# A change to a kernel

A Trainium2 kernel in Tile for eight cores. Each change is traced through the code before it is run; then its result is given, and at the end why.

## The inputs

From the reference program:

~~~python
kernel_name = 'mk_xattn_ffn_d2_seqx_r8_6b52ad'
~~~

The reference program's inputs, by name, type and shape, before any split over the cores:

~~~text
x: bfloat16 [8, 128, 512]
ctx_4096: bfloat16 [8, 128, 512]
L0_xattn_Wt: bfloat16 [128, 128]
L0_xattn_Wp: bfloat16 [128, 128]
L0_xattn_Wg: bfloat16 [128, 128]
L0_xattn_Wz: bfloat16 [128, 16]
L0_xattn_gn_w: bfloat16 [128]
L0_xattn_gn_b: bfloat16 [128]
L0_ffn_weight_q: bfloat16 [512, 512]
L0_ffn_fp8_scales: bfloat16 [2048]
L0_ffn_bias: bfloat16 [512]
L1_xattn_Wq: bfloat16 [1536, 512]
L1_xattn_Wk: bfloat16 [384, 512]
L1_xattn_Wv: bfloat16 [384, 512]
L1_xattn_Wo: bfloat16 [512, 1536]
L1_ffn_kernel: bfloat16 [512, 512]
L1_ffn_bias: bfloat16 [512]
~~~

## The kernel

This version passes the check below. Lines that stand in the diff are not repeated here, as marked.

~~~python
# ... lines 1 to 14 stand in the diff
def kernel(tc, ins, outs):
    nc = tc.nc
    V, A, G, T, S = nc.vector, nc.scalar, nc.gpsimd, nc.tensor, nc.sync
    out = outs[0]
    with (
        tc.sbuf_pool(name="w", bufs=1) as wp,
# ... lines 21 to 313 stand in the diff
~~~

## The check

Each version is built for the chip and then run in the instruction-level simulator with its race detector on. The run must end, and the outputs must be finite and agree with the reference within bounds. A version can fail by a data race, a semaphore race, a deadlock, NaN or inf, wrong values, a read of memory that it has not written, or a refusal by the build. The simulator fills memory that was never written with NaN and refuses most reads of bytes that still belong to an earlier tile. Tile gives a tile its slot at its first write; tiles of one tag take their slots in the order in which the code first writes them, while other ready work may be reordered; a deadlock over slots is found when the kernel is built.

## Change 1, to the kernel above

~~~diff
--- before.py
+++ after.py
@@ -1,14 +1,16 @@
 import math
-import numpy as np
 import concourse.bass as bass
 import concourse.tile as tile
 from concourse import mybir
 BF = mybir.dt.bfloat16
+F16 = mybir.dt.float16
 F32 = mybir.dt.float32
 ALU = mybir.AluOpType
 ACT = mybir.ActivationFunctionType
 AX = mybir.AxisListType
+ET = mybir.EngineType
 MAGIC = 12582912.0
+HB = 1536.0
 def input_shard_spec():
     m = ("core_a", "core_b", "hbm")
     return {"x": (m, None, None), "ctx_4096": (m, None, None)}
@@ -21,293 +23,472 @@
         tc.sbuf_pool(name="wk", bufs=2) as sp,
         tc.psum_pool(name="pt", bufs=2) as ptp,
         tc.psum_pool(name="pm", bufs=2) as pmp,
-        tc.psum_pool(name="pa", bufs=2) as pap,
+        tc.psum_pool(name="pa", bufs=1) as pap,
+        tc.psum_pool(name="pw", bufs=1) as pwp,
         tc.psum_pool(name="ps", bufs=2) as psp,
+        tc.manual_schedule(engines={ET.PE, ET.DVE, ET.Activation, ET.Pool, ET.SP}),
     ):
-        xs = wp.tile([128, 512], BF, name="xs")
-        cs = wp.tile([128, 512], BF, name="cs")
+        def sb(shape, dt, name):
+            return wp.tile(shape, dt, name=name)
+        def col(name, n=1):
+            return wp.tile([128, n], F32, name=name)
+        nc.scalar.preload_act_table_set("natural_log_exp_and_others")
+        cs = sb([128, 512], BF, "cs")
+        xs = sb([128, 512], BF, "xs")
+        w0 = {n: sb([128, 128], BF, "n" + n) for n in ("Wp", "Wg", "Wt")}
+        wz = sb([128, 16], BF, "wz")
+        gnw = sb([128, 1], BF, "gnw")
+        gnb = sb([128, 1], BF, "gnb")
+        wqn = sb([128, 4, 512], BF, "wqn")
+        fsc = sb([128, 4, 4], BF, "fsc")
+        b0 = sb([128, 512], BF, "b0")
+        b1 = sb([128, 512], BF, "b1")
+        wkn = sb([128, 3, 512], BF, "wkn")
+        wvn = sb([128, 3, 512], BF, "wvn")
+        wqq = sb([128, 12, 512], BF, "wqq")
+        won = sb([128, 4, 1536], BF, "won")
+        kn = sb([128, 4, 512], BF, "kn")
+        S.dma_start(out=cs[:], in_=ins["ctx_4096"][0])
+        A.dma_start(out=wz[:], in_=ins["L0_xattn_Wz"][:, :])
         S.dma_start(out=xs[:], in_=ins["x"][0])
-        A.dma_start(out=cs[:], in_=ins["ctx_4096"][0])
-        w0 = {}
-        for n in ("Wp", "Wg", "Wt"):
-            w0[n] = wp.tile([128, 128], BF, name="n" + n)
-            S.dma_start(out=w0[n][:], in_=ins["L0_xattn_" + n][:, :])
-        wz = wp.tile([128, 16], BF, name="wz")
-        A.dma_start(out=wz[:], in_=ins["L0_xattn_Wz"][:, :])
-        gnw = wp.tile([128, 1], BF, name="gnw")
-        gnb = wp.tile([128, 1], BF, name="gnb")
-        A.dma_start(out=gnw[:], in_=ins["L0_xattn_gn_w"][:].rearrange("(p o) -> p o", o=1))
-        A.dma_start(out=gnb[:], in_=ins["L0_xattn_gn_b"][:].rearrange("(p o) -> p o", o=1))
-        wqn = wp.tile([128, 4, 512], BF, name="wqn")
+        A.dma_start(out=w0["Wt"][:], in_=ins["L0_xattn_Wt"][:, :])
+        A.dma_start(out=w0["Wg"][:], in_=ins["L0_xattn_Wg"][:, :])
         S.dma_start(out=wqn[:], in_=ins["L0_ffn_weight_q"][:, :].rearrange("(b p) k -> p b k", p=128))
-        fsc = wp.tile([128, 4, 4], BF, name="fsc")
-        A.dma_start(out=fsc[:], in_=ins["L0_ffn_fp8_scales"][:].rearrange("(b p k) -> p b k", p=128, k=4))
-        b0 = wp.tile([128, 512], BF, name="b0")
-        A.dma_start(out=b0[:], in_=ins["L0_ffn_bias"][:].rearrange("(o n) -> o n", o=1).to_broadcast([128, 512]))
-        wkn = wp.tile([128, 3, 512], BF, name="wkn")
+        A.dma_start(out=w0["Wp"][:], in_=ins["L0_xattn_Wp"][:, :])
         S.dma_start(out=wkn[:], in_=ins["L1_xattn_Wk"][:, :].rearrange("(b p) k -> p b k", p=128))
-        wvn = wp.tile([128, 3, 512], BF, name="wvn")
         S.dma_start(out=wvn[:], in_=ins["L1_xattn_Wv"][:, :].rearrange("(b p) k -> p b k", p=128))
-        wqq = wp.tile([128, 12, 512], BF, name="wqq")
-        S.dma_start(out=wqq[:], in_=ins["L1_xattn_Wq"][:, :].rearrange("(b p) k -> p b k", p=128))
-        won = wp.tile([128, 4, 1536], BF, name="won")
-        S.dma_start(out=won[:], in_=ins["L1_xattn_Wo"][:, :].rearrange("(b p) k -> p b k", p=128))
-        kn = wp.tile([128, 4, 512], BF, name="kn")
+        for j in range(3):
+            S.dma_start(out=wqq[:, j * 4:j * 4 + 4, :],
+                        in_=ins["L1_xattn_Wq"][j * 512:j * 512 + 512, :].rearrange("(b p) k -> p b k", p=128))
         S.dma_start(out=kn[:], in_=ins["L1_ffn_kernel"][:, :].rearrange("(b p) f -> p b f", p=128))
-        b1 = wp.tile([128, 512], BF, name="b1")
-        A.dma_start(out=b1[:], in_=ins["L1_ffn_bias"][:].rearrange("(o n) -> o n", o=1).to_broadcast([128, 512]))
-        idf = wp.tile([128, 128], F32, name="idf")
+        for j in range(2):
+            S.dma_start(out=won[:, :, j * 768:j * 768 + 768],
+                        in_=ins["L1_xattn_Wo"][:, j * 768:j * 768 + 768].rearrange("(b p) k -> p b k", p=128))
+        idf = sb([128, 128], F32, "idf")
+        gm = sb([128, 8, 16], F32, "gm")
+        idb = sb([128, 128], BF, "idb")
+        idh = sb([128, 128], F16, "idh")
+        onb = sb([128, 128], BF, "onb")
+        o512 = sb([128, 1], BF, "o512")
+        eps = col("eps")
+        vv = sb([128, 2, 4, 97], BF, "vv")
+        V.memset(eps[:], 1e-5)
+        V.memset(onb[:], 1.0)
+        V.memset(o512[:], 1.0 / 512.0)
+        V.memset(vv[:, :, :, 96:97], 1.0)
+        G.memset(gm[:], 1.0)
+        G.affine_select(out=gm[:], in_=gm[:], compare_op=ALU.is_ge, fill=0.0, base=0,
+                        pattern=[[-16, 8], [0, 16]], channel_multiplier=1)
+        G.affine_select(out=gm[:], in_=gm[:], compare_op=ALU.is_ge, fill=0.0, base=15,
+                        pattern=[[16, 8], [0, 16]], channel_multiplier=-1)
         G.memset(idf[:], 0.0)
         G.affine_select(out=idf[:], in_=idf[:], compare_op=ALU.not_equal, fill=1.0, base=0,
                         pattern=[[-1, 128]], channel_multiplier=1)
-        idb = wp.tile([128, 128], BF, name="idb")
+        G.dma_start(out=gnw[:], in_=ins["L0_xattn_gn_w"][:].rearrange("(p o) -> p o", o=1))
+        G.dma_start(out=fsc[:], in_=ins["L0_ffn_fp8_scales"][:].rearrange("(b p k) -> p b k", p=128, k=4))
+        G.dma_start(out=gnb[:], in_=ins["L0_xattn_gn_b"][:].rearrange("(p o) -> p o", o=1))
+        G.dma_start(out=b0[:], in_=ins["L0_ffn_bias"][:].rearrange("(o n) -> o n", o=1).to_broadcast([128, 512]))
+        G.dma_start(out=b1[:], in_=ins["L1_ffn_bias"][:].rearrange("(o n) -> o n", o=1).to_broadcast([128, 512]))
         V.tensor_copy(idb[:], idf[:])
-        gtab = nc.inline_tensor(np.kron(np.eye(8), np.ones((16, 16))).astype(np.float32), name="gmask")
-        gm = wp.tile([128, 128], F32, name="gm")
-        G.dma_start(gm[:], gtab[:])
-        eps = wp.tile([128, 1], F32, name="eps")
-        V.memset(eps[:], 1e-5)
-        evi = [0]
-        def evac(o, i):
-            evi[0] += 1
-            if evi[0] % 2:
-                V.tensor_copy(o, i)
-            else:
-                A.copy(o, i)
-        def transpose_to(dst, srcs):
-            for j in range(0, len(srcs), 8):
-                part = srcs[j:j + 8]
-                p = ptp.tile([128, 1024], BF, name="ptp")
-                for i, s in enumerate(part):
-                    T.transpose(p[:, i * 128:(i + 1) * 128], s, idb[:])
-                w = len(part) * 128
-                evac(dst[:, j * 128:j * 128 + w], p[:, :w])
-        def rstd_of(var, scale=None):
-            l = sp.tile([128, 1], F32, name="lnv")
-            A.activation(l[:], var, ACT.Ln, bias=eps[:])
-            r = sp.tile([128, 1], F32, name="rstd")
-            A.activation(r[:], l[:], ACT.Exp, scale=-0.5)
-            return r
-        def stats(src):
-            st = sp.tile([128, 6], F32, name="bst")
-            V.bn_stats(st[:], src)
-            mv = sp.tile([128, 2], F32, name="bmv")
-            V.bn_aggr(mv[:], st[:])
-            return mv
-        def layernorm(src, name):
-            mv = stats(src)
-            r = rstd_of(mv[:, 1:2])
-            o = sp.tile([128, 512], BF, name=name)
-            V.tensor_scalar(o[:], src, mv[:, 0:1], r[:], ALU.subtract, ALU.mult)
-            return o
-        wzb = wp.tile([128, 8, 16], BF, name="wzb")
-        V.tensor_tensor(wzb[:], gm[:].rearrange("p (g i) -> p g i", g=8),
-                        wz[:].unsqueeze(1).to_broadcast([128, 8, 16]), ALU.mult)
-        wT0 = wp.tile([128, 3, 128], BF, name="wT0")
-        transpose_to(wT0[:].rearrange("p a b -> p (a b)"),
-                     [w0["Wp"][:], w0["Wg"][:], wzb[:].rearrange("p a b -> p (a b)")])
+        V.tensor_copy(idh[:], idf[:])
+        gmf = gm[:].rearrange("p a b -> p (a b)")
+        def flat(t):
+            return t[:].rearrange("p a b -> p (a b)")
+        def tr(srcs, dt=BF):
+            p = ptp.tile([128, 1024], dt, name="ptp")
+            for i, s in enumerate(srcs):
+                T.transpose(p[:, i * 128:(i + 1) * 128], s, (idb if dt is BF else idh)[:])
+            return p
+        sc_j = sb([128, 512], BF, "scj")
+        csum = col("csum")
+        wzb = sb([128, 8, 16], BF, "wzb")
+        V.tensor_tensor(wzb[:], gm[:], wz[:].unsqueeze(1).to_broadcast([128, 8, 16]), ALU.mult)
+        A.activation(sc_j[:], cs[:], ACT.Copy, accum_out=csum[:])
+        p = tr([flat(wzb)])
+        wzT = sb([128, 128], BF, "wzT")
+        A.copy(wzT[:], p[:, :128])
         pz = pmp.tile([128, 128], F32, name="pm")
-        T.matmul(pz[:], lhsT=w0["Wt"][:], rhs=wT0[:, 2, :], start=True, stop=True)
-        uT = wp.tile([128, 128], BF, name="uT")
-        V.tensor_copy(uT[:], pz[:])
-        pu = pmp.tile([128, 512], F32, name="pm")
+        T.matmul(pz[:], lhsT=w0["Wt"][:], rhs=wzT[:], start=True, stop=True)
+        uT = sb([128, 128], BF, "uT")
+        A.copy(uT[:], pz[:])
+        pu = psp.tile([128, 512], F32, name="ps")
         T.matmul(pu[:], lhsT=uT[:], rhs=cs[:], start=True, stop=True)
-        ust = wp.tile([128, 6], F32, name="ust")
+        st = col("xst", 6)
+        mv = col("xmv", 2)
+        V.bn_stats(st[:], xs[:])
+        V.bn_aggr(mv[:], st[:])
+        lx = col("lx")
+        rx = col("rx")
+        A.activation(lx[:], mv[:, 1:2], ACT.Ln, bias=eps[:])
+        A.activation(rx[:], lx[:], ACT.Exp, scale=-0.5)
+        p = tr([w0["Wg"][:], w0["Wp"][:]])
+        wT0 = sb([128, 2, 128], BF, "wT0")
+        V.tensor_copy(flat(wT0), p[:, :256])
+        xh = sb([128, 512], BF, "xh")
+        V.tensor_scalar(xh[:], xs[:], mv[:, 0:1], rx[:], ALU.subtract, ALU.mult)
+        pgg = pmp.tile([128, 512], F32, name="pm")
+        T.matmul(pgg[:], lhsT=wT0[:, 0, :], rhs=cs[:], start=True, stop=True)
+        gsb = sb([128, 512], F32, "gsb")
+        A.copy(gsb[:], pgg[:])
+        pp = pmp.tile([128, 512], F32, name="pm")
+        T.matmul(pp[:], lhsT=wT0[:, 1, :], rhs=xh[:], start=True, stop=True)
+        ust = col("ust", 6)
+        umv = col("umv", 2)
         V.bn_stats(ust[:], pu[:])
-        umv = wp.tile([128, 2], F32, name="umv")
         V.bn_aggr(umv[:], ust[:])
-        ue = wp.tile([128, 2], F32, name="ue")
+        ue = col("ue", 2)
         V.tensor_copy(ue[:, 0:1], umv[:, 0:1])
         V.scalar_tensor_tensor(ue[:, 1:2], umv[:, 0:1], umv[:, 0:1], umv[:, 1:2], ALU.mult, ALU.add)
-        pg = pmp.tile([128, 2], F32, name="pm")
-        T.matmul(pg[:], lhsT=gm[:], rhs=ue[:], start=True, stop=True)
-        gs = wp.tile([128, 4], F32, name="gs")
-        V.tensor_scalar(gs[:, 0:2], pg[:], 1.0 / 16, None, ALU.mult)
-        V.tensor_scalar(gs[:, 2:3], gs[:, 0:1], gs[:, 0:1], None, ALU.mult)
-        V.tensor_tensor(gs[:, 3:4], gs[:, 1:2], gs[:, 2:3], ALU.subtract)
-        uc = wp.tile([128, 512], F32, name="uc")
-        gnw32 = wp.tile([128, 2], F32, name="gnw32")
+        pg = psp.tile([128, 4], F32, name="ps")
+        T.matmul(pg[:, 0:2], lhsT=gmf, rhs=ue[:], start=True, stop=True)
+        gnw32 = col("gnw32", 4)
         V.tensor_copy(gnw32[:, 0:1], gnw[:])
         V.tensor_copy(gnw32[:, 1:2], gnb[:])
-        V.tensor_scalar(uc[:], pu[:], gs[:, 0:1], gnw32[:, 0:1], ALU.subtract, ALU.mult)
-        base = wp.tile([128, 512], F32, name="base")
-        V.scalar_tensor_tensor(base[:], cs[:], gnw32[:, 1:2], xs[:], ALU.add, ALU.add)
-        pgg = pmp.tile([128, 512], F32, name="pm")
-        T.matmul(pgg[:], lhsT=wT0[:, 1, :], rhs=cs[:], start=True, stop=True)
-        gsb = wp.tile([128, 512], F32, name="gsb")
-        A.copy(gsb[:], pgg[:])
-        xh = layernorm(xs[:], "xh")
-        pp = pmp.tile([128, 512], F32, name="pm")
-        T.matmul(pp[:], lhsT=wT0[:, 0, :], rhs=xh[:], start=True, stop=True)
-        junk = sp.tile([128, 512], F32, name="junk")
-        arow = sp.tile([128, 1], F32, name="arow")
+        V.scalar_tensor_tensor(gnw32[:, 2:3], umv[:, 0:1], -1.0, gnw32[:, 0:1], ALU.mult, ALU.mult)
+        uc = sb([128, 512], F32, "uc")
+        V.tensor_scalar(uc[:], pu[:], gnw32[:, 0:1], gnw32[:, 2:3], ALU.mult, ALU.add)
+        ucb = sb([128, 512], BF, "ucb")
+        A.activation(ucb[:], pu[:], ACT.Identity, scale=gnw32[:, 0:1], bias=gnw32[:, 2:3])
+        junk = sb([128, 512], BF, "junk")
+        arow = col("arow")
         V.scalar_tensor_tensor(junk[:], pp[:], 1.0, gsb[:], ALU.mult, ALU.mult, accum_out=arow[:])
         pa_ = pmp.tile([128, 1], F32, name="pm")
-        T.matmul(pa_[:], lhsT=gm[:], rhs=arow[:], start=True, stop=True)
-        att = sp.tile([128, 1], F32, name="att")
-        V.tensor_copy(att[:], pa_[:])
-        av = sp.tile([128, 1], F32, name="av")
-        V.scalar_tensor_tensor(av[:], att[:], att[:], gs[:, 3:4], ALU.mult, ALU.mult)
-        ar = rstd_of(av[:])
-        al = sp.tile([128, 1], F32, name="al")
-        V.tensor_tensor(al[:], ar[:], att[:], ALU.mult)
-        x1 = wp.tile([128, 512], F32, name="x1")
-        V.scalar_tensor_tensor(x1[:], uc[:], al[:], base[:], ALU.mult, ALU.add)
-        wd = wp.tile([128, 16, 128], BF, name="wd")
-        V.tensor_tensor(wd[:], wqn[:].rearrange("p b (k c) -> p (b k) c", k=4),
-                        fsc[:].rearrange("p b k -> p (b k)").unsqueeze(2).to_broadcast([128, 16, 128]), ALU.mult)
-        wdT = wp.tile([128, 4, 512], BF, name="wdT")
-        transpose_to(wdT[:].rearrange("p a b -> p (a b)"),
-                     [wd[:, nb * 4 + kb, :] for kb in range(4) for nb in range(4)])
-        xh1 = layernorm(x1[:], "xh")
-        xT1 = sp.tile([128, 4, 128], BF, name="xT")
-        transpose_to(xT1[:].rearrange("p a b -> p (a b)"), [xh1[:, i * 128:(i + 1) * 128] for i in range(4)])
-        py = pmp.tile([128, 512], F32, name="pm")
+        T.matmul(pa_[:], lhsT=gmf, rhs=arow[:], start=True, stop=True)
+        mxc = col("mxc")
+        V.scalar_tensor_tensor(mxc[:], csum[:], 1.0 / 512, mv[:, 0:1], ALU.mult, ALU.add)
+        base = sb([128, 512], F32, "base")
+        V.scalar_tensor_tensor(base[:], xs[:], mxc[:], cs[:], ALU.subtract, ALU.add)
+        bsb = sb([128, 512], BF, "bsb")
+        A.copy(bsb[:], base[:])
+        gs = col("gs", 4)
+        V.tensor_scalar(gs[:, 0:2], pg[:, 0:2], 1.0 / 16, None, ALU.mult)
+        V.scalar_tensor_tensor(gs[:, 2:3], gs[:, 0:1], -1.0, gs[:, 0:1], ALU.mult, ALU.mult)
+        V.tensor_scalar(gs[:, 3:4], gs[:, 2:3], gs[:, 1:2], 0.0, ALU.add, ALU.max)
+        at = col("at", 6)
+        A.activation(at[:, 0:1], pa_[:], ACT.Square)
+        A.activation(at[:, 1:2], at[:, 0:1], ACT.Ln, scale=gs[:, 3:4], bias=eps[:])
+        A.activation(at[:, 2:3], at[:, 1:2], ACT.Exp, scale=-0.5)
+        al = col("al")
+        A.activation(al[:], pa_[:], ACT.Copy, scale=at[:, 2:3])
+        csq = col("csq")
+        A.activation(sc_j[:], base[:], ACT.Square, accum_out=csq[:])
+        bdot = col("bdot")
+        V.scalar_tensor_tensor(junk[:], uc[:], 1.0, base[:], ALU.mult, ALU.mult, accum_out=bdot[:])
+        q = col("q", 8)
+        V.tensor_scalar(q[:, 0:1], umv[:, 1:2], gnw32[:, 0:1], gnw32[:, 0:1], ALU.mult, ALU.mult)
+        V.tensor_scalar(q[:, 1:2], q[:, 0:1], 1e-30, 512.0, ALU.max, ALU.mult)
+        V.reciprocal(q[:, 2:3], q[:, 1:2])
+        V.tensor_tensor(q[:, 3:4], bdot[:], q[:, 2:3], ALU.mult)
+        V.scalar_tensor_tensor(q[:, 4:5], q[:, 3:4], bdot[:], csq[:], ALU.mult, ALU.subtract)
+        V.tensor_scalar(q[:, 5:6], q[:, 4:5], -1.0 / 512, 0.0, ALU.mult, ALU.max)
+        V.tensor_scalar(q[:, 5:6], q[:, 5:6], 1e-5, None, ALU.add)
+        r1 = col("r1", 4)
+        A.activation(r1[:, 0:1], al[:], ACT.Square, bias=q[:, 3:4])
+        A.activation(r1[:, 1:2], r1[:, 0:1], ACT.Ln, scale=q[:, 0:1], bias=q[:, 5:6])
+        A.activation(r1[:, 2:3], r1[:, 1:2], ACT.Exp, scale=-0.5)
+        wd = sb([128, 4, 4, 128], BF, "wd")
+        for b in range(4):
+            (G if b in (1, 3) else V).tensor_tensor(
+                wd[:, b], wqn[:, b, :].rearrange("p (k c) -> p k c", k=4),
+                fsc[:, b, :].unsqueeze(2).to_broadcast([128, 4, 128]), ALU.mult)
+        p = tr([t[:, i * 128:(i + 1) * 128] for t in (ucb, bsb) for i in range(4)])
+        ubT = sb([128, 8, 128], BF, "ubT")
+        V.tensor_copy(flat(ubT), p[:])
+        pwb = pmp.tile([128, 4], F32, name="pm")
         for k in range(4):
-            T.matmul(py[:], lhsT=xT1[:, k, :], rhs=wdT[:, k, :], start=k == 0, stop=k == 3)
-        x1b = wp.tile([128, 512], F32, name="x1b")
-        G.tensor_tensor(x1b[:], x1[:], b0[:], ALU.add)
-        x2 = wp.tile([128, 512], F32, name="x2")
-        V.tensor_tensor(x2[:], py[:], x1b[:], ALU.add)
-        cT = wp.tile([128, 4, 128], BF, name="cT")
-        transpose_to(cT[:].rearrange("p a b -> p (a b)"), [cs[:, i * 128:(i + 1) * 128] for i in range(4)])
-        wkT = wp.tile([128, 4, 384], BF, name="wkT")
-        transpose_to(wkT[:].rearrange("p a b -> p (a b)"),
-                     [wkn[:, b, d * 128:(d + 1) * 128] for d in range(4) for b in range(3)])
-        wvT = wp.tile([128, 4, 384], BF, name="wvT")
-        transpose_to(wvT[:].rearrange("p a b -> p (a b)"),
-                     [wvn[:, b, d * 128:(d + 1) * 128] for d in range(4) for b in range(3)])
-        wqT = wp.tile([128, 4, 1536], BF, name="wqT")
-        transpose_to(wqT[:].rearrange("p a b -> p (a b)"),
-                     [wqq[:, b, d * 128:(d + 1) * 128] for d in range(4) for b in range(12)])
-        woT = wp.tile([128, 12, 512], BF, name="woT")
-        transpose_to(woT[:].rearrange("p a b -> p (a b)"),
-                     [won[:, b, h * 128:(h + 1) * 128] for h in range(12) for b in range(4)])
-        kT = wp.tile([96, 4, 256], BF, name="kT")
-        vv = wp.tile([128, 2, 384], BF, name="vv")
-        def kv_part(xT, j):
+            for b in range(4):
+                T.matmul(pwb[:, k:k + 1], lhsT=wd[:, b, k, :], rhs=o512[:], start=b == 0, stop=b == 3)
+        wbar = col("wbar", 4)
+        wbarn = col("wbarn", 4)
+        wbarb = sb([128, 4], BF, "wbarb")
+        V.tensor_copy(wbar[:], pwb[:])
+        V.tensor_scalar(wbarn[:], wbar[:], -1.0, None, ALU.mult)
+        V.tensor_copy(wbarb[:], wbar[:])
+        wdT = sb([128, 4, 512], BF, "wdT")
+        for k2 in range(2):
+            p = tr([wd[:, b, k2 * 2 + k, :] for k in range(2) for b in range(4)])
+            V.tensor_scalar(wdT[:, k2 * 2, :], p[:, 0:512], wbar[:, k2 * 2:k2 * 2 + 1], None, ALU.subtract)
+            A.activation(wdT[:, k2 * 2 + 1, :], p[:, 512:1024], ACT.Identity, bias=wbarn[:, k2 * 2 + 1:k2 * 2 + 2])
+        U2 = pap.tile([128, 512], F32, name="pa")
+        for k in range(4):
+            T.matmul(U2[:], lhsT=ubT[:, k, :], rhs=wdT[:, k, :], start=k == 0, stop=k == 3)
+        pB2 = pwp.tile([128, 512], F32, name="pw")
+        for k in range(4):
+            T.matmul(pB2[:], lhsT=ubT[:, 4 + k, :], rhs=wdT[:, k, :], start=k == 0, stop=k == 3)
+        B2 = sb([128, 512], F32, "B2")
+        A.copy(B2[:], pB2[:])
+        pmu = pmp.tile([128, 2], F32, name="pm")
+        for j in range(2):
+            for k in range(4):
+                T.matmul(pmu[:, j:j + 1], lhsT=ubT[:, 4 * j + k, :], rhs=wbarb[:, k:k + 1], start=k == 0, stop=k == 3)
+        mu2 = col("mu2", 2)
+        V.tensor_copy(mu2[:], pmu[:])
+        b0s = col("b0s", 2)
+        A.activation(sc_j[:], b0[:], ACT.Copy, accum_out=b0s[:, 0:1])
+        V.tensor_scalar(b0s[:, 1:2], b0s[:, 0:1], 1.0 / 512, None, ALU.mult)
+        base2 = sb([128, 512], F32, "base2")
+        V.scalar_tensor_tensor(base2[:], b0[:], b0s[:, 1:2], base[:], ALU.subtract, ALU.add)
+        x1p = sb([128, 512], F32, "x1p")
+        V.scalar_tensor_tensor(x1p[:], uc[:], al[:], base2[:], ALU.mult, ALU.add)
+        wsum = sb([128, 512], F32, "wsum")
+        V.scalar_tensor_tensor(wsum[:], U2[:], al[:], B2[:], ALU.mult, ALU.add)
+        x2b = sb([128, 512], BF, "x2b")
+        V.scalar_tensor_tensor(x2b[:], wsum[:], r1[:, 2:3], x1p[:], ALU.mult, ALU.add)
+        x2 = sb([128, 512], F32, "x2")
+        V.scalar_tensor_tensor(x2[:], wsum[:], r1[:, 2:3], x1p[:], ALU.mult, ALU.add)
+        R = col("R", 6)
+        G.tensor_tensor(R[:, 0:1], umv[:, 0:1], gs[:, 0:1], ALU.subtract)
+        G.tensor_tensor(R[:, 0:1], R[:, 0:1], gnw32[:, 0:1], ALU.mult)
+        G.tensor_tensor(R[:, 0:1], R[:, 0:1], al[:], ALU.mult)
+        G.tensor_tensor(R[:, 1:2], mxc[:], gnw32[:, 1:2], ALU.add)
+        G.tensor_tensor(R[:, 1:2], R[:, 1:2], R[:, 0:1], ALU.add)
+        G.tensor_tensor(R[:, 2:3], mu2[:, 0:1], al[:], ALU.mult)
+        G.tensor_tensor(R[:, 2:3], R[:, 2:3], mu2[:, 1:2], ALU.add)
+        G.tensor_tensor(R[:, 2:3], R[:, 2:3], r1[:, 2:3], ALU.mult)
+        G.tensor_tensor(R[:, 1:2], R[:, 1:2], R[:, 2:3], ALU.add)
+        G.tensor_tensor(R[:, 3:4], R[:, 1:2], b0s[:, 1:2], ALU.add)
+        cT = sb([128, 4, 128], BF, "cT")
+        p = tr([cs[:, i * 128:(i + 1) * 128] for i in range(4)])
+        V.tensor_copy(flat(cT), p[:, :512])
+        wkT = sb([128, 4, 384], BF, "wkT")
+        wvT = sb([128, 4, 384], BF, "wvT")
+        kvs = [(dst, src[:, b, d * 128:(d + 1) * 128]) for dst, src in ((wkT, wkn), (wvT, wvn))
+               for d in range(4) for b in range(3)]
+        for j in range(3):
+            p = tr([s for _, s in kvs[j * 8:j * 8 + 8]])
+            if j == 0:
+                V.tensor_copy(flat(wkT)[:, 0:1024], p[:])
+            elif j == 1:
+                A.copy(flat(wkT)[:, 1024:1536], p[:, :512])
+                V.tensor_copy(flat(wvT)[:, 0:512], p[:, 512:])
+            else:
+                V.tensor_copy(flat(wvT)[:, 512:1536], p[:])
+        wqT = sb([128, 4, 1536], BF, "wqT")
+        def wq_block(j):
+            for d2 in range(2):
+                p = tr([wqq[:, 4 * j + b, (2 * d2 + d) * 128:(2 * d2 + d + 1) * 128] for d in range(2) for b in range(4)])
+                o = wqT[:, 2 * d2:2 * d2 + 2, 512 * j:512 * j + 512]
+                i = p[:].rearrange("p (d n) -> p d n", d=2)
+                if d2:
+                    A.copy(o, i)
+                else:
+                    V.tensor_copy(o, i)
+        kT = sb([96, 4, 256], BF, "kT")
+        def kv_mm(xT):
             pk = pmp.tile([96, 4, 128], F32, name="pm")
             for h in range(4):
                 for d in range(4):
                     T.matmul(pk[:, h, :], lhsT=wkT[:, d, h * 96:(h + 1) * 96], rhs=xT[:, d, :],
                              start=d == 0, stop=d == 3)
-            evac(kT[:, :, j * 128:(j + 1) * 128], pk[:])
-            pv = pmp.tile([128, 384], F32, name="pm")
+            pv = pmp.tile([128, 4, 96], F32, name="pm")
             for d in range(4):
-                T.matmul(pv[:], lhsT=xT[:, d, :], rhs=wvT[:, d, :], start=d == 0, stop=d == 3)
-            evac(vv[:, j, :], pv[:])
-        kv_part(cT, 0)
-        xh2 = layernorm(x2[:], "xh")
-        xT2 = sp.tile([128, 4, 128], BF, name="xT")
-        transpose_to(xT2[:].rearrange("p a b -> p (a b)"), [xh2[:, i * 128:(i + 1) * 128] for i in range(4)])
-        kv_part(xT2, 1)
-        qT = wp.tile([96, 16, 128], BF, name="qT")
-        for g in range(4):
+                T.matmul(pv[:].rearrange("p a b -> p (a b)"), lhsT=xT[:, d, :], rhs=wvT[:, d, :], start=d == 0, stop=d == 3)
+            return pk, pv
+        pk, pv = kv_mm(cT)
+        A.copy(kT[:, :, 0:128], pk[:])
+        V.tensor_copy(vv[:, 0, :, 0:96], pv[:])
+        wq_block(0)
+        p = tr([x2b[:, i * 128:(i + 1) * 128] for i in range(4)])
+        xT2 = sb([128, 4, 128], BF, "xT2")
+        V.tensor_copy(flat(xT2), p[:, :512])
+        sqT = sb([128, 4, 128], BF, "sqT")
+        A.activation(flat(sqT), p[:, :512], ACT.Square)
+        pss = psp.tile([128, 128], F32, name="ps")
+        for d in range(4):
+            T.matmul(pss[:], lhsT=onb[:], rhs=sqT[:, d, :], start=d == 0, stop=d == 3)
+        lbc = sb([128, 128], F32, "lbc")
+        rbc = sb([128, 128], F32, "rbc")
+        A.activation(lbc[:], pss[:], ACT.Ln, scale=1.0 / 512, bias=eps[:])
+        A.activation(rbc[:], lbc[:], ACT.Exp, scale=-0.5)
+        rqc = sb([128, 128], F32, "rqc")
+        V.tensor_scalar(rqc[:], rbc[:], -1.0 / math.sqrt(96.0), None, ALU.mult)
+        r2 = col("r2")
+        V.scalar_tensor_tensor(junk[:, :128], rbc[:], 1.0, idf[:], ALU.mult, ALU.mult, accum_out=r2[:])
+        pk, pv = kv_mm(xT2)
+        V.tensor_tensor(kT[:, :, 128:256], pk[:], rbc[:96].unsqueeze(1).to_broadcast([96, 4, 128]), ALU.mult)
+        A.activation(vv[:, 1, :, 0:96], pv[:], ACT.Copy, scale=r2[:])
+        qT = sb([96, 16, 128], BF, "qT")
+        woT = sb([128, 12, 512], BF, "woT")
+        osb = sb([128, 16, 96], BF, "osb")
+        of = flat(osb)
+        oT = sb([128, 12, 128], BF, "oT")
+        mn = col("mn", 16)
+        rs = col("rs", 16)
+        def q_mm(g):
             pq = pmp.tile([96, 4, 128], F32, name="pm")
             for i in range(4):
                 h = g * 4 + i
                 for d in range(4):
                     T.matmul(pq[:, i, :], lhsT=wqT[:, d, h * 96:(h + 1) * 96], rhs=xT2[:, d, :],
                              start=d == 0, stop=d == 3)
-            evac(qT[:, g * 4:g * 4 + 4, :], pq[:])
-        sc = 1.0 / math.sqrt(96.0)
-        mx = wp.tile([128, 16], F32, name="mx")
-        nmx = wp.tile([128, 16], F32, name="nmx")
-        sm = wp.tile([128, 16], F32, name="sm")
-        rs = wp.tile([128, 16], F32, name="rs")
-        osb = wp.tile([128, 16, 96], BF, name="osb")
-        for g in range(4):
+            return pq
+        def q_ev(g, pq):
+            V.tensor_tensor(qT[:, g * 4:g * 4 + 4, :], pq[:], rqc[:96].unsqueeze(1).to_broadcast([96, 4, 128]), ALU.mult)
+        def s_mm(g):
+            r = []
+            for u in range(2):
+                ps = psp.tile([128, 2, 256], F32, name="ps")
+                for i in range(2):
+                    T.matmul(ps[:, i, :], lhsT=qT[:, g * 4 + u * 2 + i, :], rhs=kT[:, g, :], start=True, stop=True)
+                r.append(ps)
+            return r
+        def smax(g, pss):
             P = sp.tile([128, 4, 256], BF, name="P")
             for u in range(2):
                 h0 = g * 4 + u * 2
-                ps = psp.tile([128, 2, 256], F32, name="ps")
+                V.tensor_reduce(mn[:, h0:h0 + 2], pss[u][:], axis=AX.X, op=ALU.min)
                 for i in range(2):
-                    T.matmul(ps[:, i, :], lhsT=qT[:, h0 + i, :], rhs=kT[:, g, :], start=True, stop=True)
-                V.reduce_max(mx[:, h0:h0 + 2], ps[:], axis=AX.X)
-                G.tensor_scalar(nmx[:, h0:h0 + 2], mx[:, h0:h0 + 2], -sc, None, ALU.mult)
-                for i in range(2):
-                    h = h0 + i
-                    A.activation(P[:, u * 2 + i, :], ps[:, i, :], ACT.Exp, bias=nmx[:, h:h + 1], scale=sc,
-                                 accum_out=sm[:, h:h + 1])
-            V.reciprocal(rs[:, g * 4:g * 4 + 4], sm[:, g * 4:g * 4 + 4])
+                    A.activation(P[:, u * 2 + i, :], pss[u][:, i, :], ACT.Exp, bias=mn[:, h0 + i:h0 + i + 1], scale=-1.0)
+            return P
+        def p_tr(P):
+            p = tr([P[:, i, s * 128:(s + 1) * 128] for i in range(4) for s in range(2)])
             PT = sp.tile([128, 8, 128], BF, name="PT")
-            transpose_to(PT[:].rearrange("p a b -> p (a b)"),
-                         [P[:, i, s * 128:(s + 1) * 128] for i in range(4) for s in range(2)])
-            po = pap.tile([128, 4, 96], F32, name="pa")
+            return p, PT
+        def pv_mm(g, PT):
+            po = pap.tile([128, 4, 97], F32, name="pa")
             for i in range(4):
                 for s in range(2):
-                    T.matmul(po[:, i, :], lhsT=PT[:, i * 2 + s, :], rhs=vv[:, s, g * 96:(g + 1) * 96],
-                             start=s == 0, stop=s == 1)
-            V.tensor_tensor(osb[:, g * 4:g * 4 + 4, :], po[:],
+                    T.matmul(po[:, i, :], lhsT=PT[:, i * 2 + s, :], rhs=vv[:, s, g, :], start=s == 0, stop=s == 1)
+            return po
+        def norm(g, po):
+            V.reciprocal(rs[:, g * 4:g * 4 + 4], po[:, :, 96])
+            V.tensor_tensor(osb[:, g * 4:g * 4 + 4, :], po[:, :, 0:96],
                             rs[:, g * 4:g * 4 + 4].unsqueeze(2).to_broadcast([128, 4, 96]), ALU.mult)
-        oT = wp.tile([128, 12, 128], BF, name="oT")
-        of = osb[:].rearrange("p a b -> p (a b)")
-        transpose_to(oT[:].rearrange("p a b -> p (a b)"), [of[:, i * 128:(i + 1) * 128] for i in range(12)])
-        pw = pmp.tile([128, 512], F32, name="pm")
-        for k in range(12):
-            T.matmul(pw[:], lhsT=oT[:, k, :], rhs=woT[:, k, :], start=k == 0, stop=k == 11)
-        x3 = wp.tile([128, 512], F32, name="x3")
-        V.tensor_tensor(x3[:], pw[:], x2[:], ALU.add)
-        am = wp.tile([128, 4], F32, name="am")
-        for f in range(4):
-            p = ptp.tile([128, 512], BF, name="ptp")
-            for d in range(4):
-                T.transpose(p[:, d * 128:(d + 1) * 128], kn[:, d, f * 128:(f + 1) * 128], idb[:])
-            V.tensor_reduce(am[:, f:f + 1], p[:], axis=AX.X, op=ALU.max, apply_absolute_value=True)
-        V.tensor_scalar(am[:], am[:], 1e-30, 1.0 / 127.0, ALU.max, ALU.mult)
-        pR = pmp.tile([128, 512], F32, name="pm")
-        for f in range(4):
-            T.matmul(pR[:, f * 128:(f + 1) * 128], lhsT=am[:, f:f + 1].to_broadcast([128, 128]), rhs=idf[:],
-                     start=True, stop=True)
-        ksc = wp.tile([128, 512], F32, name="ksc")
-        V.tensor_copy(ksc[:], pR[:])
-        kinv = wp.tile([128, 512], F32, name="kinv")
-        V.reciprocal(kinv[:], ksc[:])
-        kq = wp.tile([128, 4, 512], BF, name="kq")
-        for d in range(4):
+        def o_tr(g):
+            p = tr([of[:, i * 128:(i + 1) * 128] for i in range(3 * g, 3 * g + 3)])
+            A.copy(oT[:, 3 * g:3 * g + 3, :].rearrange("p a b -> p (a b)"), p[:, :384])
+        def wo_block(j, eng):
+            p = tr([won[:, b, (2 * j + h) * 128:(2 * j + h + 1) * 128] for h in range(2) for b in range(4)])
+            o = woT[:, 2 * j:2 * j + 2, :].rearrange("p a b -> p (a b)")
+            if eng is A:
+                A.copy(o, p[:])
+            else:
+                V.tensor_copy(o, p[:])
+        k01 = sb([128, 512], F32, "k01")
+        k23 = sb([128, 512], F32, "k23")
+        kab = sb([128, 512], BF, "kab")
+        am = col("am", 12)
+        kinv = sb([128, 512], F32, "kinv")
+        ksc = sb([128, 512], F32, "ksc")
+        kq = sb([128, 4, 512], BF, "kq")
+        kd = sb([128, 4, 512], BF, "kd")
+        def kw_absmax():
+            ab = sb([128, 4, 512], BF, "kabs")
+            A.activation(ab[:].rearrange("p a b -> p (a b)"), kn[:].rearrange("p a b -> p (a b)"), ACT.Abs)
+            G.tensor_tensor(k01[:], ab[:, 0, :], ab[:, 1, :], ALU.max)
+            G.tensor_tensor(k23[:], ab[:, 2, :], ab[:, 3, :], ALU.max)
+            G.tensor_tensor(kab[:], k01[:], k23[:], ALU.max)
+        def kw_scale():
+            p = tr([kab[:, f * 128:(f + 1) * 128] for f in range(4)])
+            V.tensor_reduce(am[:, 0:4], p[:, :512].rearrange("p (a b) -> p a b", a=4), axis=AX.X, op=ALU.max)
+            V.tensor_scalar(am[:, 4:8], am[:, 0:4], 1e-30, 1.0 / 127.0, ALU.max, ALU.mult)
+            V.reciprocal(am[:, 8:12], am[:, 4:8])
+            for j, dst in ((8, kinv), (4, ksc)):
+                pR = pmp.tile([128, 512], F32, name="pm")
+                for f in range(4):
+                    T.matmul(pR[:, f * 128:(f + 1) * 128], lhsT=am[:, j + f:j + f + 1].to_broadcast([128, 128]),
+                             rhs=idf[:], start=True, stop=True)
+                A.copy(dst[:], pR[:])
+        def kw_quant(d):
             t = sp.tile([128, 512], F32, name="kt")
             G.tensor_tensor(t[:], kn[:, d, :], kinv[:], ALU.mult)
             V.tensor_scalar(kq[:, d, :], t[:], MAGIC, -MAGIC, ALU.add, ALU.add)
-        bm = wp.tile([128, 1], F32, name="bm")
-        V.tensor_reduce(bm[:], b1[:], axis=AX.X, op=ALU.max, apply_absolute_value=True)
-        bs = wp.tile([128, 2], F32, name="bs")
-        V.tensor_scalar(bs[:, 0:1], bm[:], 1e-30, 1.0 / 32767.0, ALU.max, ALU.mult)
-        V.reciprocal(bs[:, 1:2], bs[:, 0:1])
-        bq = wp.tile([128, 512], F32, name="bq")
-        V.tensor_scalar(bq[:], b1[:], bs[:, 1:2], MAGIC, ALU.mult, ALU.add)
-        V.tensor_scalar(bq[:], bq[:], -MAGIC, bs[:, 0:1], ALU.add, ALU.mult)
-        mv = stats(x3[:])
-        r3 = rstd_of(mv[:, 1:2])
-        xc = sp.tile([128, 512], F32, name="xc")
-        V.tensor_scalar(xc[:], x3[:], mv[:, 0:1], r3[:], ALU.subtract, ALU.mult)
-        xm = sp.tile([128, 3], F32, name="xm")
-        V.tensor_reduce(xm[:, 0:1], xc[:], axis=AX.X, op=ALU.max, apply_absolute_value=True)
-        V.tensor_scalar(xm[:, 1:2], xm[:, 0:1], 1e-30, 1.0 / 127.0, ALU.max, ALU.mult)
-        V.reciprocal(xm[:, 2:3], xm[:, 1:2])
-        xr = sp.tile([128, 512], F32, name="xr")
-        V.tensor_scalar(xr[:], xc[:], xm[:, 2:3], MAGIC, ALU.mult, ALU.add)
-        xi = sp.tile([128, 512], BF, name="xi")
-        V.tensor_scalar(xi[:], xr[:], -MAGIC, None, ALU.add)
-        xT3 = sp.tile([128, 4, 128], BF, name="xT")
-        transpose_to(xT3[:].rearrange("p a b -> p (a b)"), [xi[:, i * 128:(i + 1) * 128] for i in range(4)])
+            G.tensor_tensor(kd[:, d, :], kq[:, d, :], ksc[:], ALU.mult)
+        bq = sb([128, 512], F32, "bq")
+        def kw_bias():
+            bs = col("bs", 3)
+            V.tensor_reduce(bs[:, 2:3], b1[:], axis=AX.X, op=ALU.max, apply_absolute_value=True)
+            V.tensor_scalar(bs[:, 0:1], bs[:, 2:3], 1e-30, 1.0 / 32767.0, ALU.max, ALU.mult)
+            V.reciprocal(bs[:, 1:2], bs[:, 0:1])
+            V.tensor_scalar(bq[:], b1[:], bs[:, 1:2], MAGIC, ALU.mult, ALU.add)
+            V.tensor_scalar(bq[:], bq[:], -MAGIC, bs[:, 0:1], ALU.add, ALU.mult)
+        kw_bias()
+        pq = q_mm(0)
+        q_ev(0, pq)
+        s = s_mm(0)
+        wq_block(1)
+        P = smax(0, s)
+        pq = q_mm(1)
+        q_ev(1, pq)
+        wq_block(2)
+        kw_absmax()
+        pw = None
+        for g in range(4):
+            if g < 3:
+                s = s_mm(g + 1)
+            p, PT = p_tr(P)
+            V.tensor_copy(flat(PT), p[:])
+            if g < 3:
+                Pn = smax(g + 1, s)
+            if g < 2:
+                pq = q_mm(g + 2)
+                q_ev(g + 2, pq)
+            po = pv_mm(g, PT)
+            norm(g, po)
+            if g == 0:
+                kw_scale()
+            if g < 3:
+                wo_block(2 * g, A)
+                wo_block(2 * g + 1, V)
+            if g:
+                kw_quant(g - 1)
+            if g == 3:
+                kw_quant(3)
+            o_tr(g)
+            if g == 1:
+                pw = pwp.tile([128, 512], F32, name="pw")
+                for k in range(3):
+                    T.matmul(pw[:], lhsT=oT[:, k, :], rhs=woT[:, k, :], start=k == 0, stop=False)
+            if g >= 1:
+                for k in range(3 * g, 3 * g + 3):
+                    T.matmul(pw[:], lhsT=oT[:, k, :], rhs=woT[:, k, :], start=False, stop=k == 11)
+            if g < 3:
+                P = Pn
+        x3 = sb([128, 512], F32, "x3")
+        V.tensor_tensor(x3[:], pw[:], x2[:], ALU.add)
+        c = col("c", 16)
+        A.activation(sc_j[:], x3[:], ACT.Copy, accum_out=c[:, 0:1])
+        V.tensor_reduce(c[:, 1:2], x3[:], axis=AX.X, op=ALU.max)
+        V.tensor_reduce(c[:, 2:3], x3[:], axis=AX.X, op=ALU.min)
+        V.tensor_scalar(c[:, 3:4], c[:, 0:1], 1.0 / 512, None, ALU.mult)
+        V.tensor_tensor(c[:, 4:5], c[:, 1:2], c[:, 3:4], ALU.subtract)
+        V.scalar_tensor_tensor(c[:, 5:6], c[:, 3:4], c[:, 2:3], c[:, 4:5], ALU.subtract, ALU.max)
+        V.tensor_scalar(c[:, 6:7], c[:, 5:6], 1e-30, 1.0 / 127.0, ALU.max, ALU.mult)
+        V.reciprocal(c[:, 7:8], c[:, 6:7])
+        xt = sb([128, 512], F32, "xt")
+        V.tensor_scalar(xt[:], x3[:], c[:, 3:4], c[:, 7:8], ALU.subtract, ALU.mult)
+        xr = sb([128, 512], F16, "xr")
+        V.tensor_scalar(xr[:], xt[:], HB, None, ALU.add)
+        nm = col("nm")
+        G.tensor_scalar(nm[:], c[:, 3:4], -1.0, None, ALU.mult)
+        A.activation(sc_j[:], x3[:], ACT.Square, bias=nm[:], accum_out=c[:, 8:9])
+        A.activation(c[:, 9:10], c[:, 8:9], ACT.Ln, scale=1.0 / 512, bias=eps[:])
+        A.activation(c[:, 10:11], c[:, 9:10], ACT.Exp, scale=-0.5)
+        A.activation(c[:, 11:12], c[:, 10:11], ACT.Copy, scale=c[:, 6:7])
+        p = tr([xr[:, i * 128:(i + 1) * 128] for i in range(4)], F16)
+        xT3 = sb([128, 4, 128], BF, "xT3")
+        V.tensor_scalar(flat(xT3), p[:, :512], HB, None, ALU.subtract)
         pf = pmp.tile([128, 512], F32, name="pm")
         for k in range(4):
-            T.matmul(pf[:], lhsT=xT3[:, k, :], rhs=kq[:, k, :], start=k == 0, stop=k == 3)
-        y = sp.tile([128, 512], F32, name="y")
-        V.scalar_tensor_tensor(y[:], pf[:], xm[:, 1:2], ksc[:], ALU.mult, ALU.mult)
-        V.tensor_tensor(y[:], y[:], bq[:], ALU.add)
-        ym = sp.tile([128, 3], F32, name="ym")
+            T.matmul(pf[:], lhsT=xT3[:, k, :], rhs=kd[:, k, :], start=k == 0, stop=k == 3)
+        y = sb([128, 512], F32, "y")
+        V.scalar_tensor_tensor(y[:], pf[:], c[:, 11:12], bq[:], ALU.mult, ALU.add)
+        ym = col("ym", 5)
         V.tensor_reduce(ym[:, 0:1], y[:], axis=AX.X, op=ALU.max, apply_absolute_value=True)
         V.tensor_scalar(ym[:, 1:2], ym[:, 0:1], 1e-30, 1.0 / 127.0, ALU.max, ALU.mult)
         V.reciprocal(ym[:, 2:3], ym[:, 1:2])
-        yr = sp.tile([128, 512], F32, name="yr")
-        V.tensor_scalar(yr[:], y[:], ym[:, 2:3], MAGIC, ALU.mult, ALU.add)
-        V.tensor_scalar(yr[:], yr[:], -MAGIC, None, ALU.add)
-        mine = wp.tile([128, 512], BF, name="mine")
-        V.scalar_tensor_tensor(mine[:], yr[:], ym[:, 1:2], x3[:], ALU.mult, ALU.add)
-        every = wp.tile([128, 8, 512], BF, name="every")
+        hb = col("hb")
+        V.memset(hb[:], MAGIC)
+        yr = sb([128, 512], F32, "yr")
+        A.activation(yr[:], y[:], ACT.Identity, scale=ym[:, 2:3], bias=hb[:])
+        V.tensor_scalar(yr[:], yr[:], -MAGIC, ym[:, 1:2], ALU.add, ALU.mult)
+        mine = sb([128, 512], BF, "mine")
+        V.scalar_tensor_tensor(mine[:], yr[:], R[:, 3:4], x3[:], ALU.add, ALU.add)
+        every = sb([128, 8, 512], BF, "every")
         with tc.collective(replica_groups=[list(range(8))], shared_outs=[every[:]], sems=1) as cc:
             (recv,) = cc.sems
             inc = cc.remote_dma_broadcast_einops(every[:], mine[:], remote_sem=recv, repeat="R p f -> S p R f")
             cc.wait_inc(recv, inc, acquire=[every[:]])
-        S.dma_start(out=out[:, :, :].rearrange("r p f -> p r f"), in_=every[:])
+        for r in range(4):
+            (S if r % 2 else A).dma_start(out=out[2 * r:2 * r + 2, :, :].rearrange("r p f -> p r f"),
+                                          in_=every[:, 2 * r:2 * r + 2, :])
~~~

### Trace

1. Hunks in order.
 - Imports: `numpy` goes; `F16`, `ET` and `HB = 1536.0` arrive.
 - Pools: `pa` drops to `bufs=1`, `pw` is added with `bufs=1`, and `tc.manual_schedule` covers all five engines.
 - Loads: reordered over S, A and G; `wqq` in three pieces, `won` in two.
 - Constants: `gm` built by `affine_select` instead of an inline table; `idh`, `onb`, `o512` and the ones column of `vv` are new.
 - Layer 0: centred algebra (`uc`, `base`, `q`, `r1`, `wbar`, `U2`, `B2`, `R`); tags `pm`, `ps`, `pt`, `pa`, `pw`.
 - Attention: `x2b`, `rbc`, `r2`, negated scores, a 97-column `vv`, and a pipelined loop over g.
 - Last FFN: `kab`, `kd`, F16 rounding, `R` added at the end.
 - Output: four DMAs on A and S.

2. Imports and space. The only `np` use was `gtab`, which is removed. PSUM: `ptp` is 1024 two-byte elements, one 2 KiB bank. Banks are pt 2 + pm 2 + pa 1 + pw 1 + ps 2 = 8, exactly the 8 present. In SBUF the large natural weights are about 43 KiB, seventeen F32 [512] tiles 34 KiB, and transposed weights, `every` and the rest about 92 KiB. With `wk` at 2 x 6 KiB the total is near 181 KiB, under about 208.

3. Does program order on every engine deadlock over slots? It does not if each tile's last reader comes before the first write of the tile that takes its slot.
 - `pm`, two slots: `pz`, `pgg`, `pp`, `pa_`, `pwb`, `pmu`, `pk`, `pv`, and so on. `pp` needs `uT` done, earlier. `pa_` needs `gsb`, earlier. `pwb` needs the `arow` instruction, earlier. `pmu` needs `al`, the last reader of `pa_`, written before `wd`. The later `pk`/`pv`, `pq` and `pR` are evacuated right after their matmuls.
 - `ps`: `pu`, `pg`, `pss`, then pairs. `pss` needs `ucb` and `uc` finished, both earlier. `s_mm(0)` needs `gs` and `lbc`. `s_mm(1)` at g=0 follows `smax(0, s)`; at g=2 `s_mm(3)` follows `smax(2)`, issued in trip 1.
 - `pa`, one slot: `U2` is read by `wsum` before `po` of g=0; each `norm(g, po)` precedes the next `pv_mm`.
 - `pw`, one slot: `pB2` is copied to `B2` long before the `pw` of g=1.
 - `P`: at g=1 `smax(2)` takes the slot of P0, whose reader `p_tr(P)` ran at g=0. `PT` and `kt` have the same distance.
 No backward edge exists, so no deadlock.

4. Two engines on one bank. `V.tensor_scalar(wdT[:, k2 * 2, :], p[:, 0:512], ...)` and `A.activation(wdT[:, k2 * 2 + 1, :], p[:, 512:1024], ...)` share a bank, as do `xT2`/`sqT` and `uc`/`ucb`. The Trainium skill's PSUM page says even read against read collides. Tile serialises same-bank accesses of two engines, and manual order does not remove its semaphores. Closed.

5. Accumulation groups. In `pwb`, `pmu`, `pk`, `pq` and `po`, each column group runs start to stop before the next begins, so the bank-wide bit clear that the PSUM page describes damages no open sum. The long group `pw` starts at g=1 with k=0..2, continues 3..5, 6..8, 9..11, and stops at 11. Its bank is alone in pool `pw`, so no other `start` reaches it.

6. Are `oT` and `woT` ready? `o_tr(0)` fills `oT` 0..2, `o_tr(1)` 3..5. At g=0 `wo_block(0)` and `(1)` fill `woT` 0..3, at g=1 4..7, at g=2 8..11. Trip 1 reads 0..5, trip 3 reads 9..11: all earlier. `q_mm(1)` reads `wqT` columns 384..767, from blocks 0 and 1; `wq_block(1)` comes before. `q_mm(2)` needs up to 1151, block 2, placed before the loop.

7. Layer 0 algebra. `gm`: p-16g >= 0 and 15-p+16g >= 0, which is the 16-wide block mask. `uc` = gnw(u - mean u) is centred; `base` subtracts the x and ctx means. The variance of uc·al+base is q0(al+q3)² + (csq-bdot·q3)/512; `q[:, 4:5]` is q3·bdot-csq and `q[:, 5:6]` negates, divides, clamps and adds 1e-5. `r1` uses that as Ln scale and bias: correct. `wbar` averages `wd` over n through `o512`; `wdT` minus `wbar` makes the output centred. `R` restores mxc + gnb + (mean u - group mean)·gnw·al, then r1(al·mu0+mu1), then mean b0. These match the dropped constants.

8. Attention algebra. `pss` with `onb` gives each token's square sum on every partition; 1/512 and Ln/Exp give `rbc`. The diagonal with `idf` gives `r2`, used per token for V. `rqc` carries -1/sqrt(96), so scores are negated; `mn` is the minimum, and Exp with scale -1 gives exp(s - max). Column 96 of `vv` is 1 for both halves from `V.memset`, and later writes touch only 0:96, so `po[:, :, 96]` is the row sum.

9. Last FFN. Is `xr` in F16 an integer rounding? 1536±127 lies in [1024, 2048), where the F16 spacing is 1; `xT3` subtracts 1536 and integers up to 127 are exact in BF. `c[:, 5:6]` is max(mean-min, max-mean), the absolute maximum. `c[:, 11:12]` = rstd·scale. `kd` = kq·ksc rounded to BF adds about 2^-9 relative error, which averages over 512 terms and can move an occasional output level by 1/127 of the row maximum. `kab` is exact, since maxima of BF values stay BF. `yr` with bias `hb`=MAGIC rounds as before, and `R[:, 3:4]` is added once, to `x3`. Only tolerance remains open here.

10. Operand legality. G touches only SBUF: `kn`, `kinv`, `kd`, `R` inputs, `wd`. Two-input V instructions have at most one PSUM tensor (`U2` with `B2`, `pp` with `gsb`, `pk` with `rbc`), and all start at partition 0. The F16 transpose writes an F16 PSUM tile with `idh`. `accum_out` targets are F32 columns although `junk` became BF; matmul outputs are F32. `ACT.Copy` takes only a scale operand, never a bias tensor. Whether the builder objects to any of these forms is not shown by a line.

11. Unwritten reads. `pg[:, 0:2]` is the only part read of four columns; `p[:, :256]`, `:384` and `:512` match the transposes written. `am` columns 0..11, `c` columns 0..11 and `gnw32` 0..2 are written before use. The split loads cover `wqq` blocks 0..11 and `won` columns 0..1535.

12. Output. Rows 2r..2r+1 for r=0..3 cover all eight; `every` is acquired by `cc.wait_inc(recv, inc, acquire=[every[:]])`, and the A and S reads follow as tracked accesses of that tile.

13. Weighing. No slot cycle, stray index or wrong formula was found. The riskiest new access is the open `pw` group across trips 1 to 3, closed by its own one-bank pool and by `start=k == 0` occurring once. Left over are rounding drift in the centred algebra and `kd`, and builder acceptance of new operand forms. The forecast is a pass.

Verdict before the run: it passes the check (chance of passing: 82 in 100).

### Result

The version was refused by the build.

~~~text
AssertionError: tensor_tensor on nc.gpsimd: max with in0 dt.bfloat16, in1 dt.bfloat16 and out dt.float32 has no Pool-engine datapath: with a floating-point out the Pool engine runs only pow, or add, subtract and mult on floating-point inputs (neuron-cc: NCC_IBIR766 "the Pool engine only supports pow/add/subtract/mult for float TensorTensor", or NCC_IXCG966 / NCC_IXCG083 when in0 is a 32- or 64-bit integer); use nc.vector.tensor_tensor
~~~

## Trying a fix

The message refuses a `tensor_tensor` on `nc.gpsimd` whose operation is max, with two bfloat16 inputs and a float32 output: with a floating-point output the Pool engine has only pow, add, subtract and mult. That is `G.tensor_tensor(k01[:], ab[:, 0, :], ab[:, 1, :], ALU.max)` in `kw_absmax`, since `ab` is BF and `k01` F32. Change 1 added it. The `k23` line has the same dtypes, and the `kab` line takes max of two F32 tiles into BF, also a floating-point output, so both would be refused next. The other printed `G.tensor_tensor` calls use add, subtract or mult. The repair has to supply an engine that computes max and reads these SBUF tiles. The message names `nc.vector.tensor_tensor`, and moving all three maxima to V keeps the absolute-maximum tree and its dtypes.

~~~diff
--- before.py
+++ after.py
@@ -376,7 +376,7 @@
             ab = sb([128, 4, 512], BF, "kabs")
             A.activation(ab[:].rearrange("p a b -> p (a b)"), kn[:].rearrange("p a b -> p (a b)"), ACT.Abs)
-            G.tensor_tensor(k01[:], ab[:, 0, :], ab[:, 1, :], ALU.max)
-            G.tensor_tensor(k23[:], ab[:, 2, :], ab[:, 3, :], ALU.max)
-            G.tensor_tensor(kab[:], k01[:], k23[:], ALU.max)
+            V.tensor_tensor(k01[:], ab[:, 0, :], ab[:, 1, :], ALU.max)
+            V.tensor_tensor(k23[:], ab[:, 2, :], ab[:, 3, :], ALU.max)
+            V.tensor_tensor(kab[:], k01[:], k23[:], ALU.max)
         def kw_scale():
             p = tr([kab[:, f * 128:(f + 1) * 128] for f in range(4)])
~~~

All three maxima leave the Pool engine, and no other printed Pool `tensor_tensor` uses max. The values stay exact, and no tile or slot is added. V now waits in program order for the `ACT.Abs` on A, which needs only `kn` and work written earlier, so no cycle arises. The risk left is what the refusal hid: another operand form, a race, or drift in the centred algebra. That weighs moderately against a pass. Chance of passing: 77 in 100.

The patched version passed the check.

The run shows that with the three maxima moved no refusal is left, and that nothing hidden behind them fails the check; that the `k23` and `kab` calls would be refused too follows from the message's rule, since the build stopped at one call; the patched version was not run on a chip. The patch cures the fault: the refused operation is no longer asked of Pool. Since V runs in program order, the V instructions behind the maxima now wait for the `ACT.Abs` too. It gives up Pool's share of the absolute-maximum work: the three instructions now stand in V's queue, among the attention evacuations.

## Why change 1 failed

The rule comes from the message: a Pool `tensor_tensor` with a floating-point output has a short list of operations, and max is not on it, wherever the operands lie. Before the change the kernel's Pool `tensor_tensor` calls used only `ALU.add` and `ALU.mult`, and the maximum over `kn` was taken by `V.tensor_reduce` with `apply_absolute_value=True`, so no maximum reached Pool.

On a chip. The build refuses this version, so no program exists and nothing reaches a chip.

The trace in hindsight. Step 10 went wrong. It wrote "G touches only SBUF: `kn`, `kinv`, `kd`, `R` inputs, `wd`", testing memory only and leaving out `k01`, `k23` and `kab`. It never set the ALU operation beside the engine, although only the three calls in `kw_absmax` give G a `tensor_tensor` with `ALU.max`. Step 9 looked at `kab` for exactness alone. The Trainium skill's GPSIMD page names max among the elementwise work to put on VectorE, for speed: a prompt to look, though not the rule. Step 10 closed with acceptance "not shown by a line", and step 13 still forecast a pass. The slot order of step 3 and the one-bank `pw` group of step 5 hold: the patched version keeps both and passes.

To carry over. When a change puts `tensor_tensor` on the Pool engine, check the ALU operation together with the input and output dtypes, not just that the operands lie in SBUF: with a floating-point out, only pow, or add, subtract and mult on floating-point inputs, are accepted, and any other operation, max among them, is refused.
